# Division of the layer-0 outer products between the GpSimd and Vector engines (VECTOR_TILES schedule)

A Trainium2 kernel in raw Bass, reviewed for correctness before it was run.

## The reference

~~~python
import numpy as np
import jax
import jax.numpy as jnp
def _softmax(x, axis=-1):
    return jax.nn.softmax(x, axis=axis)
def _gelu(x):
    return jax.nn.gelu(x, approximate=True)
def _silu(x):
    return jax.nn.silu(x)
def _sigmoid(x):
    return jax.nn.sigmoid(x)
def _layernorm(x, axis=-1, eps=1e-05):
    m = jnp.mean(x, axis=axis, keepdims=True)
    v = jnp.var(x, axis=axis, keepdims=True)
    return (x - m) / jnp.sqrt(v + eps)
def _scatter_add(tgt, idx, src, axis=0):
    return tgt.at[idx].add(src)
def _segment_sum(src, seg, n):
    return jax.ops.segment_sum(src, seg, n)
kernel_name = 'mk_dlrm_tower_d1_rec_r8_2c91ea'
def setup_inputs(seed: int=0):
    np.random.seed(seed)
    _w = jnp.asarray
    def _rec_inputs():
        import jax
        import jax.numpy as jnp
        _tk = jax.random.key(seed)
        dense_ctx = jax.random.normal(jax.random.fold_in(_tk, 190), (1024, 16), jnp.float32)
        ids = jnp.stack([jax.random.randint(jax.random.fold_in(_tk, 200 + f), (1024,), 0, v, jnp.int32) for f, v in enumerate([1250, 125000, 1000, 125000, 1000, 12500, 1250, 1000, 1000, 125000, 1000, 1000, 1250, 125000, 1000, 12500, 125000, 1000, 1250, 125000, 12500, 1000, 1250, 12500, 12500, 125000, 1000, 1000, 1000, 1250, 12500, 12500])], axis=1)
        tbl_0 = 0.05 * jax.random.normal(jax.random.fold_in(_tk, 500 + 0), (1250, 16), jnp.float32)
        tbl_1 = 0.05 * jax.random.normal(jax.random.fold_in(_tk, 500 + 1), (125000, 16), jnp.float32)
        tbl_2 = 0.05 * jax.random.normal(jax.random.fold_in(_tk, 500 + 2), (1000, 16), jnp.float32)
        tbl_3 = 0.05 * jax.random.normal(jax.random.fold_in(_tk, 500 + 3), (125000, 16), jnp.float32)
        tbl_4 = 0.05 * jax.random.normal(jax.random.fold_in(_tk, 500 + 4), (1000, 16), jnp.float32)
        tbl_5 = 0.05 * jax.random.normal(jax.random.fold_in(_tk, 500 + 5), (12500, 16), jnp.float32)
        tbl_6 = 0.05 * jax.random.normal(jax.random.fold_in(_tk, 500 + 6), (1250, 16), jnp.float32)
        tbl_7 = 0.05 * jax.random.normal(jax.random.fold_in(_tk, 500 + 7), (1000, 16), jnp.float32)
        tbl_8 = 0.05 * jax.random.normal(jax.random.fold_in(_tk, 500 + 8), (1000, 16), jnp.float32)
        tbl_9 = 0.05 * jax.random.normal(jax.random.fold_in(_tk, 500 + 9), (125000, 16), jnp.float32)
        tbl_10 = 0.05 * jax.random.normal(jax.random.fold_in(_tk, 500 + 10), (1000, 16), jnp.float32)
        tbl_11 = 0.05 * jax.random.normal(jax.random.fold_in(_tk, 500 + 11), (1000, 16), jnp.float32)
        tbl_12 = 0.05 * jax.random.normal(jax.random.fold_in(_tk, 500 + 12), (1250, 16), jnp.float32)
        tbl_13 = 0.05 * jax.random.normal(jax.random.fold_in(_tk, 500 + 13), (125000, 16), jnp.float32)
        tbl_14 = 0.05 * jax.random.normal(jax.random.fold_in(_tk, 500 + 14), (1000, 16), jnp.float32)
        tbl_15 = 0.05 * jax.random.normal(jax.random.fold_in(_tk, 500 + 15), (12500, 16), jnp.float32)
        tbl_16 = 0.05 * jax.random.normal(jax.random.fold_in(_tk, 500 + 16), (125000, 16), jnp.float32)
        tbl_17 = 0.05 * jax.random.normal(jax.random.fold_in(_tk, 500 + 17), (1000, 16), jnp.float32)
        tbl_18 = 0.05 * jax.random.normal(jax.random.fold_in(_tk, 500 + 18), (1250, 16), jnp.float32)
        tbl_19 = 0.05 * jax.random.normal(jax.random.fold_in(_tk, 500 + 19), (125000, 16), jnp.float32)
        tbl_20 = 0.05 * jax.random.normal(jax.random.fold_in(_tk, 500 + 20), (12500, 16), jnp.float32)
        tbl_21 = 0.05 * jax.random.normal(jax.random.fold_in(_tk, 500 + 21), (1000, 16), jnp.float32)
        tbl_22 = 0.05 * jax.random.normal(jax.random.fold_in(_tk, 500 + 22), (1250, 16), jnp.float32)
        tbl_23 = 0.05 * jax.random.normal(jax.random.fold_in(_tk, 500 + 23), (12500, 16), jnp.float32)
        tbl_24 = 0.05 * jax.random.normal(jax.random.fold_in(_tk, 500 + 24), (12500, 16), jnp.float32)
        tbl_25 = 0.05 * jax.random.normal(jax.random.fold_in(_tk, 500 + 25), (125000, 16), jnp.float32)
        tbl_26 = 0.05 * jax.random.normal(jax.random.fold_in(_tk, 500 + 26), (1000, 16), jnp.float32)
        tbl_27 = 0.05 * jax.random.normal(jax.random.fold_in(_tk, 500 + 27), (1000, 16), jnp.float32)
        tbl_28 = 0.05 * jax.random.normal(jax.random.fold_in(_tk, 500 + 28), (1000, 16), jnp.float32)
        tbl_29 = 0.05 * jax.random.normal(jax.random.fold_in(_tk, 500 + 29), (1250, 16), jnp.float32)
        tbl_30 = 0.05 * jax.random.normal(jax.random.fold_in(_tk, 500 + 30), (12500, 16), jnp.float32)
        tbl_31 = 0.05 * jax.random.normal(jax.random.fold_in(_tk, 500 + 31), (12500, 16), jnp.float32)
        _rk = jax.random.fold_in(_tk, 7)
        W_top1 = 0.0693375 * jax.random.normal(jax.random.fold_in(_tk, 801), (208, 512), jnp.float32)
        W_top2 = 0.0441942 * jax.random.normal(jax.random.fold_in(_tk, 802), (512, 256), jnp.float32)
        W_top3 = 0.0625 * jax.random.normal(jax.random.fold_in(_tk, 803), (256, 1), jnp.float32)
        b_top1 = jnp.zeros((512,), jnp.float32)
        b_top2 = jnp.zeros((256,), jnp.float32)
        return (dense_ctx, ids, tbl_0, tbl_1, tbl_2, tbl_3, tbl_4, tbl_5, tbl_6, tbl_7, tbl_8, tbl_9, tbl_10, tbl_11, tbl_12, tbl_13, tbl_14, tbl_15, tbl_16, tbl_17, tbl_18, tbl_19, tbl_20, tbl_21, tbl_22, tbl_23, tbl_24, tbl_25, tbl_26, tbl_27, tbl_28, tbl_29, tbl_30, tbl_31, W_top1, b_top1, W_top2, b_top2, W_top3)
    dense_ctx, ids, tbl_0, tbl_1, tbl_2, tbl_3, tbl_4, tbl_5, tbl_6, tbl_7, tbl_8, tbl_9, tbl_10, tbl_11, tbl_12, tbl_13, tbl_14, tbl_15, tbl_16, tbl_17, tbl_18, tbl_19, tbl_20, tbl_21, tbl_22, tbl_23, tbl_24, tbl_25, tbl_26, tbl_27, tbl_28, tbl_29, tbl_30, tbl_31, W_top1, b_top1, W_top2, b_top2, W_top3 = _rec_inputs()
    def _L0_rec_setup():
        import jax, jax.numpy as jnp
        import numpy as np
        B, M, D = (2048, 32, 16)
        LAYERS = [64, 64, 64]
        key = jax.random.key(seed)
        ks = jax.random.split(key, 4)
        inp = {'embeddings': jax.random.normal(ks[0], (B, M, D), dtype=jnp.float32)}
        hk_1 = M
        for i, hk in enumerate(LAYERS):
            scale = (2.0 / (M * hk_1 + hk)) ** 0.5
            inp[f'W{i}'] = jax.random.normal(ks[i + 1], (M, hk_1, hk), dtype=jnp.float32) * scale
            hk_1 = hk
        return inp
    _L0_rec_all = _L0_rec_setup()
    _L0_rec_in = {k: v for k, v in _L0_rec_all.items() if k in ('W0', 'W1', 'W2')}
    del _L0_rec_all
    return {'dense_ctx': dense_ctx, 'ids': ids, 'tbl_0': tbl_0, 'tbl_1': tbl_1, 'tbl_2': tbl_2, 'tbl_3': tbl_3, 'tbl_4': tbl_4, 'tbl_5': tbl_5, 'tbl_6': tbl_6, 'tbl_7': tbl_7, 'tbl_8': tbl_8, 'tbl_9': tbl_9, 'tbl_10': tbl_10, 'tbl_11': tbl_11, 'tbl_12': tbl_12, 'tbl_13': tbl_13, 'tbl_14': tbl_14, 'tbl_15': tbl_15, 'tbl_16': tbl_16, 'tbl_17': tbl_17, 'tbl_18': tbl_18, 'tbl_19': tbl_19, 'tbl_20': tbl_20, 'tbl_21': tbl_21, 'tbl_22': tbl_22, 'tbl_23': tbl_23, 'tbl_24': tbl_24, 'tbl_25': tbl_25, 'tbl_26': tbl_26, 'tbl_27': tbl_27, 'tbl_28': tbl_28, 'tbl_29': tbl_29, 'tbl_30': tbl_30, 'tbl_31': tbl_31, 'W_top1': W_top1, 'b_top1': b_top1, 'W_top2': W_top2, 'b_top2': b_top2, 'W_top3': W_top3, 'L0_rec_W0': _L0_rec_in['W0'], 'L0_rec_W1': _L0_rec_in['W1'], 'L0_rec_W2': _L0_rec_in['W2']}
def reference(dense_ctx, ids, tbl_0, tbl_1, tbl_2, tbl_3, tbl_4, tbl_5, tbl_6, tbl_7, tbl_8, tbl_9, tbl_10, tbl_11, tbl_12, tbl_13, tbl_14, tbl_15, tbl_16, tbl_17, tbl_18, tbl_19, tbl_20, tbl_21, tbl_22, tbl_23, tbl_24, tbl_25, tbl_26, tbl_27, tbl_28, tbl_29, tbl_30, tbl_31, W_top1, b_top1, W_top2, b_top2, W_top3, L0_rec_W0, L0_rec_W1, L0_rec_W2):
    import jax
    import jax.numpy as jnp
    def _L0_rec_ref(embeddings, W0, W1, W2):
        import jax, jax.numpy as jnp
        import numpy as np
        B, M, D = (2048, 32, 16)
        LAYERS = [64, 64, 64]
        x0 = embeddings
        xk = x0
        outs = []
        for W in (W0, W1, W2):
            xk = jax.nn.relu(jnp.einsum('bmd,bhd,mhk->bkd', x0, xk, W))
            outs.append(jnp.sum(xk, axis=2))
        return jnp.concatenate(outs, axis=1)
    e = jnp.stack([tbl_0[ids[:, 0]], tbl_1[ids[:, 1]], tbl_2[ids[:, 2]], tbl_3[ids[:, 3]], tbl_4[ids[:, 4]], tbl_5[ids[:, 5]], tbl_6[ids[:, 6]], tbl_7[ids[:, 7]], tbl_8[ids[:, 8]], tbl_9[ids[:, 9]], tbl_10[ids[:, 10]], tbl_11[ids[:, 11]], tbl_12[ids[:, 12]], tbl_13[ids[:, 13]], tbl_14[ids[:, 14]], tbl_15[ids[:, 15]], tbl_16[ids[:, 16]], tbl_17[ids[:, 17]], tbl_18[ids[:, 18]], tbl_19[ids[:, 19]], tbl_20[ids[:, 20]], tbl_21[ids[:, 21]], tbl_22[ids[:, 22]], tbl_23[ids[:, 23]], tbl_24[ids[:, 24]], tbl_25[ids[:, 25]], tbl_26[ids[:, 26]], tbl_27[ids[:, 27]], tbl_28[ids[:, 28]], tbl_29[ids[:, 29]], tbl_30[ids[:, 30]], tbl_31[ids[:, 31]]], axis=1)
    z = _L0_rec_ref(e, L0_rec_W0, L0_rec_W1, L0_rec_W2)
    z = z.reshape(z.shape[0], -1)
    h = jnp.concatenate([z, dense_ctx], axis=1)
    h = jnp.maximum(h @ W_top1 + b_top1, 0.0)
    h = jnp.maximum(h @ W_top2 + b_top2, 0.0)
    y = h @ W_top3
    return y
_drawn_inputs = setup_inputs
def setup_inputs(seed=0):
    import zlib
    import numpy as np
    out = dict(_drawn_inputs(seed))
    spreads = {'b_top1': (0.0, 2.0), 'b_top2': (0.0, 0.8)}
    factors = {'tbl_0': 8.0,
     'tbl_1': 8.0,
     'tbl_2': 8.0,
     'tbl_3': 8.0,
     'tbl_4': 8.0,
     'tbl_5': 8.0,
     'tbl_6': 8.0,
     'tbl_7': 8.0,
     'tbl_8': 8.0,
     'tbl_9': 8.0,
     'tbl_10': 8.0,
     'tbl_11': 8.0,
     'tbl_12': 8.0,
     'tbl_13': 8.0,
     'tbl_14': 8.0,
     'tbl_15': 8.0,
     'tbl_16': 8.0,
     'tbl_17': 8.0,
     'tbl_18': 8.0,
     'tbl_19': 8.0,
     'tbl_20': 8.0,
     'tbl_21': 8.0,
     'tbl_22': 8.0,
     'tbl_23': 8.0,
     'tbl_24': 8.0,
     'tbl_25': 8.0,
     'tbl_26': 8.0,
     'tbl_27': 8.0,
     'tbl_28': 8.0,
     'tbl_29': 8.0,
     'tbl_30': 8.0,
     'tbl_31': 8.0,
     'L0_rec_W0': 3.688,
     'L0_rec_W1': 8.0,
     'L0_rec_W2': 8.0,
     'dense_ctx': 7.483}
    for name, (base, spread) in spreads.items():
        noise = np.random.default_rng([zlib.crc32(name.encode()), seed]).standard_normal(out[name].shape)
        drawn = base * np.exp(spread * noise) if base else spread * noise
        out[name] = jnp.asarray(drawn.astype(out[name].dtype))
    for name, factor in factors.items():
        out[name] = (out[name] * factor).astype(out[name].dtype)
    return out
~~~

## The kernel before

This version passed the check below.

~~~python
import concourse.bass as bass
from concourse import mybir
from contextlib import ExitStack
LAYER0_TILES = (0, 1, 2, 3, 4)
LAYER0_MATES = ((0, 16, 0), (16, 16, 67), (32, 16, 78), (48, 32, 11), (80, 16, 60), (96, 16, 67), (112, 16, 124))
VECTOR_TILES = {}
def cin_tower_kernel(nc, dense_t, ids, tables, w_top1, b_top1, w_top2, b_top2, w_top3,
                     w0_in, w0_swapped_in, w1_in, w2_in, y_out):
    fp32, i32 = mybir.dt.float32, mybir.dt.int32
    ALU, ACT = mybir.AluOpType, mybir.ActivationFunctionType
    P = 128
    BATCH, FIELDS = ids.shape
    EMB = tables[0].shape[1]
    HID = w1_in.shape[2]
    CTX = dense_t.shape[0]
    TOP1, TOP2 = w_top1.shape[1], w_top2.shape[1]
    BT = P
    TILES = BATCH // BT
    PAR = 2
    PERIODS = TILES * PAR
    HALF = 512
    N = 2 * HALF
    DH = HALF // BT
    QUAD = P // FIELDS
    ROWS = FIELDS * HID // P
    PAIRS = ROWS // 2
    L0 = len(LAYER0_TILES)
    RING0 = 4
    GROUPS = [(0, 4, 3), (4, 4, 2), (8, 2, 1), (10, 2, 1), (12, 2, 1), (14, 2, 1)]
    FIRST_SLOT = [sum(c * d for _, c, d in GROUPS[:g]) for g in range(len(GROUPS) + 1)]
    LISTS = 3
    AHEAD = 3
    RING = 3
    STEPS = 2 * ROWS
    L2_AT = ROWS
    NEXT_AT = ROWS - 2 * AHEAD
    YV = 96
    COPIES = P + ROWS
    FIELDS_AT = {(0, 18): 2}
    SUM0 = {}
    def at(step):
        return step // STEPS, step % STEPS
    for k, s in enumerate((4, 6, 8, 9, 9)):
        SUM0.setdefault((0, s), []).append((k, 1))
    for k, s in enumerate((34, 34, 36, 38, 39)):
        SUM0.setdefault(at(s), []).append((k, 2))
    for q in range(3, PERIODS):
        FIELDS_AT[q - 2, 2] = q
        for k, s in enumerate((33, 33, 33, 36, 36)):
            SUM0.setdefault(at((q - 2) * STEPS + s), []).append((k, q))
    TOWER = [(0, 2), (2, 2), (4, 2), (6, 1), (7, 1)]
    TOWER_AT = {(5, 8): (0, 0), (6, 8): (0, 1), (7, 8): (0, 2), (8, 8): (0, 3),
                (9, 8): (1, 0), (10, 8): (1, 1), (11, 8): (1, 2), (12, 8): (1, 3),
                (13, 8): (2, 0), (14, 8): (2, 1), (14, 14): (2, 2), (14, 20): (2, 3),
                (14, 26): (3, 0), (15, 2): (3, 1), (15, 6): (3, 2), (15, 10): (3, 3)}
    STAGES = 4
    def on_vector(q, k):
        return q < 2 or k in VECTOR_TILES
    def made_before(q, k, vector):
        return sum(on_vector(a, b) == vector for a in range(q + 1) for b in range(L0) if (a, b) < (q, k))
    def base(p):
        return AHEAD + 2 * PAIRS * p
    def pair_no(p, layer, u):
        if layer == 2:
            return base(p) + PAIRS + u - (AHEAD if p == PERIODS - 1 else 0)
        if u >= AHEAD:
            return base(p) + u - AHEAD
        return u if p == 0 else base(p - 1) + PAIRS - AHEAD + u
    def slot(q, t):
        g = max(g for g, group in enumerate(GROUPS) if group[0] <= t)
        first, count, depth = GROUPS[g]
        return FIRST_SLOT[g] + q % depth * count + t - first
    def landed(q, g):
        return q - 1 if g == 0 else q
    def wait_for(eng, sem, value):
        if value > 0:
            eng.wait_ge(sem, value)
    with ExitStack() as ctx:
        def sb(name, shape, dt=fp32):
            return ctx.enter_context(nc.sbuf_tensor(name, shape, dt))
        def ps(name, shape):
            return ctx.enter_context(nc.psum_tensor(name, shape, fp32))
        def sem(name):
            return ctx.enter_context(nc.semaphore(name))
        w0 = sb("w0", [P, L0, HID])
        w1 = sb("w1", [P, ROWS, HID])
        w2 = sb("w2", [P, ROWS, HID])
        t1a = sb("t1a", [P, TOP1])
        t1b = sb("t1b", [HID + CTX, TOP1])
        t2 = sb("t2", [P, TOP1 // P, TOP2])
        t3 = sb("t3", [P, TOP2 // P])
        b1 = sb("b1", [P, TOP1 // P])
        b2 = sb("b2", [P, TOP2 // P])
        ident = sb("ident", [P, P])
        idx = sb("idx", [P, TILES, FIELDS], i32)
        emb = [sb(f"emb{n}", [P, FIELDS * EMB]) for n in range(2)]
        rows = sb("rows", [P, FIRST_SLOT[-1], N])
        mates = sb("mates", [P, N])
        prod0 = sb("prod0", [P, RING0, N])
        prod = sb("prod", [P, RING, 2, N])
        zin12 = [sb(f"zin12{n}", [P, N]) for n in range(2)]
        zin3_field = sb("zin3_field", [HID + FIELDS, N])
        zin3, field = zin3_field[0:HID, :], zin3_field[HID:HID + FIELDS, :]
        adds = sb("adds", [P, HALF])
        half12 = sb("half12", [P, BT])
        half3 = sb("half3", [HID, BT])
        za = sb("za", [P, BATCH])
        zb_yv = sb("zb_yv", [P, BATCH])
        zb, yv = zb_yv[0:HID + CTX, :], zb_yv[YV:YV + 1, :]
        h1 = sb("h1", [P, TOP1 // P, 2 * BT])
        h2 = sb("h2", [P, TOP2 // P, 2 * BT])
        w0_swapped = h1[:, :, :].rearrange("p m b -> p (m b)")[:, 0:L0 * HID].rearrange("p (t k) -> p t k", k=HID)
        x = [ps(f"x{n}", [P, N]) for n in "ab"]
        acc = [ps(f"acc{n}", [P, HALF]) for n in "ab"]
        acc0 = ps("acc0", [P, HALF])
        spread = ps("spread", [P, HALF])
        tower = spread
        field_dram = nc.dram_tensor("field_dram", [LISTS, COPIES, N], fp32, kind="Internal").ap()
        s_w0, s_w0sum, s_w12 = sem("s_w0"), sem("s_w0sum"), sem("s_w12")
        s_top, s_idx, s_ctx = sem("s_top"), sem("s_idx"), sem("s_ctx")
        s_ident0, s_ident = sem("s_ident0"), sem("s_ident")
        s_gather = [sem(f"s_gather{n}") for n in range(2)]
        s_turned, s_field, s_listed = sem("s_turned"), sem("s_field"), sem("s_listed")
        s_mates = sem("s_mates")
        s_rows = [sem(f"s_rows{g}") for g in range(len(GROUPS))]
        s_first = [sem(f"s_first{t}") for t in range(2)]
        s_prod0v, s_prod0p = sem("s_prod0v"), sem("s_prod0p")
        s_prod, s_used = sem("s_prod"), sem("s_used")
        s_l0 = sem("s_l0")
        s_x1, s_x2 = sem("s_x1"), sem("s_x2")
        s_z1, s_z2, s_z3 = sem("s_z1"), sem("s_z2"), sem("s_z3")
        s_add12, s_add3 = sem("s_add12"), sem("s_add3")
        s_za, s_zb, s_last = sem("s_za"), sem("s_zb"), sem("s_last")
        s_tower, s_act, s_y = sem("s_tower"), sem("s_act"), sem("s_y")
        def tower_cols(g):
            first, count = TOWER[g]
            return slice(first * BT, (first + count) * BT)
        block = ctx.enter_context(nc.Block())
        @block.sync
        def _(sp):
            def list_fields(q):
                sp.wait_ge(s_field, q + 1)
                if q >= LISTS:
                    sp.wait_ge(s_prod, pair_no(q - LISTS, 1, PAIRS - 1) + 1)
                for start, count, m in ((0, 4, 0), (HID, 4, ROWS), (P, 1, 0)):
                    to = bass.AP(field_dram.tensor, (q % LISTS * COPIES + start) * N, [[N, ROWS], [ROWS * N, count], [1, N]])
                    part = bass.AP(zin3_field[:, :].tensor, (HID + m) * N, [[N, ROWS], [0, count], [1, N]])
                    sp.dma_start(to, part).then_inc(s_listed, 16)
                sp.wait_ge(s_listed, (q + 1) * 48)
            def mates_in(q):
                wait_for(sp, s_prod0v, made_before(q, 0, True))
                wait_for(sp, s_prod0p, made_before(q, 0, False))
                for first, count, copy in LAYER0_MATES:
                    sp.dma_start(mates[first:first + count, :],
                                 field_dram[q % LISTS, copy:copy + count, :]).then_inc(s_mates, 16)
            def spread_rows(q, t, count, done):
                part = bass.AP(field_dram.tensor, (q % LISTS * COPIES + t) * N, [[N, P], [1, count * N]])
                to = slot(q, t)
                sp.dma_start(rows[:, to:to + count, :], part).then_inc(done, 16)
            def rows_in(q, g):
                t, count, depth = GROUPS[g]
                if q >= depth:
                    sp.wait_ge(s_prod, pair_no(q - depth, 2, (t + count) // 2 - 1) + 1)
                wait_for(sp, s_rows[g], landed(q, g) * 16)
                spread_rows(q, t, count, s_rows[g])
            sp.dma_start(idx[:, :, :], ids.rearrange("(i b) f -> b i f", b=BT)).then_inc(s_idx, 16)
            sp.dma_start(w0[:, :, :], w0_in).then_inc(s_w0, 16)
            sp.dma_start(w0_swapped, w0_swapped_in).then_inc(s_w0, 16)
            for w, w_in in ((w1, w1_in), (w2, w2_in)):
                sp.dma_start(w[:, :, :], w_in).then_inc(s_w12, 16)
            sp.dma_start(t1a[:, :], w_top1[0:P, :]).then_inc(s_top, 16)
            sp.dma_start(t1b[:, :], w_top1[P:, :]).then_inc(s_top, 16)
            sp.dma_start(t2[:, :, :], w_top2.rearrange("(t p) n -> p t n", p=P)).then_inc(s_top, 16)
            sp.dma_start(t3[:, :], w_top3.rearrange("(t p) o -> p (t o)", p=P),
                         allow_slow_non_contiguous=True).then_inc(s_top, 16)
            sp.dma_start(b1[:, :], b_top1.rearrange("(t p) -> p t", p=P),
                         allow_slow_non_contiguous=True).then_inc(s_top, 16)
            sp.dma_start(b2[:, :], b_top2.rearrange("(t p) -> p t", p=P),
                         allow_slow_non_contiguous=True).then_inc(s_top, 16)
            sp.dma_start(zb[HID:HID + CTX, :], dense_t).then_inc(s_ctx, 16)
            list_fields(0)
            mates_in(0)
            for h in range(2):
                spread_rows(0, 2 * h, 2, s_first[h])
            rows_in(0, 1)
            list_fields(1)
            mates_in(1)
            rows_in(1, 0)
            rows_in(0, 2)
            rows_in(1, 1)
            for g in range(3, len(GROUPS)):
                rows_in(0, g)
            stored = 0
            def store(g):
                sp.wait_ge(s_act, (g + 1) * STAGES)
                sp.dma_start(y_out[tower_cols(g), :].rearrange("b o -> o b"), yv[:, tower_cols(g)]).then_inc(s_y, 16)
            for p in range(PERIODS):
                if p + 2 < PERIODS:
                    list_fields(p + 2)
                    mates_in(p + 2)
                    rows_in(p + 2, 0)
                    rows_in(p + 2, 1)
                if p + 1 < PERIODS:
                    for g in range(2, len(GROUPS)):
                        rows_in(p + 1, g)
                if p in (8, 12, 14):
                    store(stored)
                    stored += 1
            for g in range(stored, len(TOWER)):
                store(g)
            sp.wait_ge(s_y, len(TOWER) * 16)
        @block.gpsimd
        def _(pool):
            nc.gpsimd.memset(ident[:, :], 0.0).then_inc(s_ident0, 1)
            pool.wait_ge(s_ident0, 1)
            nc.gpsimd.affine_select(out=ident[:, :], in_=ident[:, :], compare_op=ALU.not_equal, fill=1.0,
                                    base=0, pattern=[[-1, P]], channel_multiplier=1).then_inc(s_ident, 1)
            def gather(i, fields):
                wait_for(pool, s_turned, (i - 1) * PAR)
                for f in fields:
                    pool.indirect_dma_start(
                        out=emb[i % 2][:, f * EMB:(f + 1) * EMB], out_offset=None, in_=tables[f],
                        in_offset=bass.IndirectOffsetOnAxis(ap=idx[:, i, f:f + 1], axis=0)
                    ).then_inc(s_gather[i % 2], 16)
            def product0(q, k):
                t = LAYER0_TILES[k]
                if k == 0:
                    pool.drain()
                    pool.wait_ge(s_mates, (q + 1) * len(LAYER0_MATES) * 16)
                if t in (0, 4):
                    pool.wait_ge(s_rows[t // 4], (landed(q, t // 4) + 1) * 16)
                wait_for(pool, s_l0, q * L0 + k - RING0 + 1)
                nc.gpsimd.tensor_tensor(prod0[:, (q * L0 + k) % RING0, :], rows[:, slot(q, t), :], mates[:, :],
                                        ALU.mult).then_inc(s_prod0p, 1)
            def sum_d(p, z, tmp, half, out, add, done):
                Q = HALF // 2
                n = (p // 2) * 5 + 2 * (p % 2)
                nc.gpsimd.tensor_tensor(tmp[:, 0:HALF], z[:, 0:HALF], z[:, HALF:N], ALU.add).then_inc(add, 1)
                pool.wait_ge(add, n + 1)
                nc.gpsimd.tensor_tensor(tmp[:, 0:Q], tmp[:, 0:Q], tmp[:, Q:HALF], ALU.add).then_inc(add, 1)
                pool.wait_ge(add, n + 2)
                a, b = tmp[:, 0:BT], tmp[:, BT:Q]
                if p % 2 == 0:
                    nc.gpsimd.tensor_tensor(half[:, :], a, b, ALU.add).then_inc(done, 1)
                else:
                    nc.gpsimd.tensor_tensor(tmp[:, 0:BT], a, b, ALU.add).then_inc(add, 1)
                    pool.wait_ge(add, n + 3)
                    pool.wait_ge(done, p)
                    i = p // 2
                    nc.gpsimd.tensor_tensor(out[:, i * BT:(i + 1) * BT], tmp[:, 0:BT], half[:, :],
                                            ALU.add).then_inc(done, 1)
            def sum12(p):
                pool.drain()
                pool.wait_ge(s_z1, p + 1)
                pool.wait_ge(s_z2, p + 1)
                wait_for(pool, s_za, p)
                sum_d(p, zin12[p % 2][:, :], adds, half12, za, s_add12, s_za)
            def sum3(p):
                pool.drain()
                pool.wait_ge(s_z3, p + 1)
                wait_for(pool, s_zb, p)
                sum_d(p, zin3[:, :], adds[0:HID, :], half3, zb[0:HID, :], s_add3, s_zb)
            pool.wait_ge(s_idx, 16)
            gather(0, range(FIELDS))
            gather(1, range(FIELDS))
            for p in range(PERIODS):
                i = p // 2 + 2
                if p > 0:
                    sum3(p - 1)
                if i < TILES:
                    gather(i, range((p % 2) * FIELDS // 2, (p % 2 + 1) * FIELDS // 2))
                made = [k for k in range(L0) if p + 2 < PERIODS and not on_vector(p + 2, k)]
                for k in made[:RING0]:
                    product0(p + 2, k)
                sum12(p)
                for k in made[RING0:]:
                    product0(p + 2, k)
        @block.vector
        def _(dve):
            dve.wait_ge(s_w0, 32)
            nc.vector.tensor_tensor(w0[:, :, :], w0[:, :, :], w0_swapped, ALU.add).then_inc(s_w0sum, 1)
            def product0(q, k):
                t = LAYER0_TILES[k]
                if k == min(k for k in range(L0) if on_vector(q, k)):
                    dve.wait_ge(s_mates, (q + 1) * len(LAYER0_MATES) * 16)
                if q == 0 and t < 4:
                    dve.wait_ge(s_first[t // 2], 16)
                else:
                    dve.wait_ge(s_rows[t // 4], (landed(q, t // 4) + 1) * 16)
                wait_for(dve, s_l0, q * L0 + k - RING0 + 1)
                nc.vector.tensor_tensor(prod0[:, (q * L0 + k) % RING0, :], rows[:, slot(q, t), :], mates[:, :],
                                        ALU.mult).then_inc(s_prod0v, 1)
            def outer(p, layer, u):
                n = pair_no(p, layer, u)
                t = 2 * u
                if layer == 1:
                    if p == 0 and t < GROUPS[0][1]:
                        dve.wait_ge(s_first[u], 16)
                    else:
                        for g, (start, _, _) in enumerate(GROUPS):
                            if t == start:
                                dve.wait_ge(s_rows[g], (landed(p, g) + 1) * 16)
                if u == 0:
                    if layer == 1:
                        dve.wait_ge(s_x1, p + 1)
                    else:
                        dve.wait_ge(s_x2, p + 1)
                wait_for(dve, s_used, n - RING + 1)
                at = slot(p, t)
                xs = x[p % PAR][:, :].rearrange("q (o n) -> q o n", o=1).to_broadcast([P, 2, N])
                nc.vector.tensor_tensor(prod[:, n % RING, :, :], rows[:, at:at + 2, :], xs, ALU.mult).then_inc(s_prod, 1)
            for k in range(L0):
                product0(0, k)
            for u in range(AHEAD):
                outer(0, 1, u)
            for p in range(PERIODS):
                for u in range(AHEAD, PAIRS):
                    outer(p, 1, u)
                    if p == 0:
                        product0(1, u - AHEAD)
                if p + 1 < PERIODS:
                    for u in range(AHEAD):
                        outer(p + 1, 1, u)
                for u in range(PAIRS):
                    outer(p, 2, u)
                    for k in VECTOR_TILES:
                        if p + 2 < PERIODS and u == VECTOR_TILES[k]:
                            product0(p + 2, k)
            dve.wait_ge(s_z3, PERIODS)
            nc.vector.tensor_reduce(prod0[0:HID, 0, 0:BT], zin3[:, :].rearrange("k (d b) -> k b d", b=BT),
                                    mybir.AxisListType.X, ALU.add).then_inc(s_last, 1)
            dve.wait_ge(s_last, 1)
            dve.wait_ge(s_zb, PERIODS - 1)
            nc.vector.tensor_tensor(zb[0:HID, BATCH - BT:BATCH], prod0[0:HID, 0, 0:BT], half3[:, :], ALU.add).then_inc(s_zb, 1)
        @block.tensor
        def _(pe):
            def turn_fields(q, towers):
                wait_for(pe, s_field, q)
                wait_for(pe, s_act, towers)
                i = q // PAR
                if q % PAR == 0:
                    pe.wait_ge(s_gather[i % 2], (i // 2 + 1) * FIELDS * 16)
                by_d = emb[i % 2][:, :].rearrange("b (m d) -> b d m", d=EMB)
                for d in range(2 * DH):
                    part = slice(d % QUAD * FIELDS, (d % QUAD + 1) * FIELDS)
                    mm = nc.tensor.matmul(spread[part, d // QUAD * BT:(d // QUAD + 1) * BT],
                                          by_d[:, (q % PAR) * 2 * DH + d, :], ident[:, :], start=True, stop=True)
                mm.then_inc(s_turned, 1)
            def contract(to, w, operand, first, last):
                for c in range(2):
                    mm = nc.tensor.matmul(to[c * HID:(c + 1) * HID, :], w, operand[:, c * HALF:(c + 1) * HALF],
                                          start=first, stop=last)
                return mm
            def layer0(k, q):
                if on_vector(q, k):
                    pe.wait_ge(s_prod0v, made_before(q, k, True) + 1)
                else:
                    pe.wait_ge(s_prod0p, made_before(q, k, False) + 1)
                if k == 0:
                    wait_for(pe, s_z1, q)
                contract(acc0, w0[:, k, :], prod0[:, (q * L0 + k) % RING0, :], k == 0, k == L0 - 1).then_inc(s_l0, 1)
            def outer(p, layer, u, half):
                n = pair_no(p, layer, u)
                t = 2 * u + half
                if half == 0:
                    pe.wait_ge(s_prod, n + 1)
                if t == 0:
                    if layer == 1:
                        wait_for(pe, s_z3, p - 1)
                    else:
                        pe.wait_ge(s_z2, p + 1)
                mm = contract(acc[p % PAR], (w1 if layer == 1 else w2)[:, t, :], prod[:, n % RING, half, :],
                              t == 0, t == ROWS - 1)
                if half == 1:
                    mm.then_inc(s_used, 1)
            def tower_step(g, stage, fields):
                first, count = TOWER[g]
                width = count * BT
                cols = tower_cols(g)
                wait_for(pe, s_act, g * STAGES + stage)
                pe.wait_ge(s_field, fields)
                if stage == 0:
                    pe.wait_ge(s_za, (first + count) * PAR)
                    pe.wait_ge(s_zb, (first + count) * PAR)
                if stage < 2:
                    for j in range(2):
                        m = slice((2 * stage + j) * P, (2 * stage + j + 1) * P)
                        to = tower[:, j * width:(j + 1) * width]
                        nc.tensor.matmul(to, t1a[:, m], za[:, cols], start=True, stop=False)
                        mm = nc.tensor.matmul(to, t1b[:, m], zb[:, cols], start=False, stop=True)
                if stage == 2:
                    for j in range(TOP2 // P):
                        for k in range(TOP1 // P):
                            mm = nc.tensor.matmul(tower[:, j * width:(j + 1) * width], t2[:, k, j * P:(j + 1) * P],
                                                  h1[:, k, 0:width], start=(k == 0), stop=(k == TOP1 // P - 1))
                if stage == 3:
                    for k in range(TOP2 // P):
                        mm = nc.tensor.matmul(tower[0:1, 0:width], t3[:, k:k + 1], h2[:, k, 0:width],
                                              start=(k == 0), stop=(k == TOP2 // P - 1))
                mm.then_inc(s_tower, 1)
            pe.wait_ge(s_ident, 1)
            turn_fields(0, 0)
            turn_fields(1, 0)
            pe.wait_ge(s_w0sum, 1)
            for k in range(L0):
                layer0(k, 0)
            pe.wait_ge(s_w12, 32)
            pe.wait_ge(s_top, 6 * 16)
            pe.wait_ge(s_ctx, 16)
            for u in range(AHEAD):
                for half in range(2):
                    outer(0, 1, u, half)
            towers, turned = 0, 2
            for p in range(PERIODS):
                for s in range(STEPS):
                    if s < NEXT_AT:
                        outer(p, 1, AHEAD + s // 2, s % 2)
                    elif s < L2_AT:
                        if p + 1 < PERIODS:
                            outer(p + 1, 1, (s - NEXT_AT) // 2, s % 2)
                    else:
                        outer(p, 2, (s - L2_AT) // 2, s % 2)
                    if (p, s) in FIELDS_AT:
                        turn_fields(FIELDS_AT[p, s], towers)
                        turned += 1
                    for k, q in SUM0.get((p, s), []):
                        layer0(k, q)
                    if (p, s) in TOWER_AT:
                        g, stage = TOWER_AT[p, s]
                        tower_step(g, stage, turned)
                        towers += 1
            for stage in range(STAGES):
                tower_step(len(TOWER) - 1, stage, turned)
        @block.scalar
        def _(act):
            def fields_out(q):
                act.wait_ge(s_turned, q + 1)
                wait_for(act, s_listed, q * 48)
                by_d = field[:, :].rearrange("m (g d b) -> m g d b", d=QUAD, b=BT)
                turned = spread[:, 0:2 * BT].rearrange("q (g b) -> q g b", b=BT)
                for d in range(QUAD):
                    last = nc.scalar.activation(by_d[:, :, d, :], turned[d * FIELDS:(d + 1) * FIELDS, :, :], ACT.Copy)
                last.then_inc(s_field, 1)
            def relu_twice(to, src, done):
                for c in range(2):
                    for h in range(2):
                        last = nc.scalar.activation(to[h * HID:(h + 1) * HID, c * HALF:(c + 1) * HALF],
                                                    src[c * HID:(c + 1) * HID, :], ACT.Relu)
                last.then_inc(done, 1)
            def relu_once(to, src, done):
                for c in range(2):
                    last = nc.scalar.activation(to[:, c * HALF:(c + 1) * HALF], src[c * HID:(c + 1) * HID, :], ACT.Relu)
                last.then_inc(done, 1)
            def relu1(q):
                act.wait_ge(s_l0, (q + 1) * L0)
                if q >= PAR:
                    act.wait_ge(s_prod, pair_no(q - PAR, 2, PAIRS - 1) + 1)
                    act.wait_ge(s_za, q - 1)
                relu_twice(x[q % PAR], acc0, s_x1)
                relu_once(zin12[q % PAR][0:HID, :], acc0, s_z1)
            def relu2(p):
                act.wait_ge(s_used, pair_no(p, 1, PAIRS - 1) + 1)
                relu_twice(x[p % PAR], acc[p % PAR], s_x2)
                relu_once(zin12[p % PAR][HID:P, :], acc[p % PAR], s_z2)
            def relu3(p):
                act.wait_ge(s_used, pair_no(p, 2, PAIRS - 1) + 1)
                wait_for(act, s_zb, p)
                relu_once(zin3, acc[p % PAR], s_z3)
            def tower_step(g, stage):
                width = TOWER[g][1] * BT
                act.wait_ge(s_tower, g * STAGES + stage + 1)
                if stage < 2:
                    for j in range(2):
                        m = 2 * stage + j
                        done = nc.scalar.activation(h1[:, m, 0:width], tower[:, j * width:(j + 1) * width], ACT.Relu,
                                                    bias=b1[:, m:m + 1])
                if stage == 2:
                    for j in range(TOP2 // P):
                        done = nc.scalar.activation(h2[:, j, 0:width], tower[:, j * width:(j + 1) * width], ACT.Relu,
                                                    bias=b2[:, j:j + 1])
                if stage == 3:
                    done = nc.scalar.activation(yv[:, tower_cols(g)], tower[0:1, 0:width], ACT.Copy)
                done.then_inc(s_act, 1)
            fields_out(0)
            fields_out(1)
            relu1(0)
            act.wait_ge(s_top, 6 * 16)
            for p in range(PERIODS):
                for s in range(STEPS):
                    if s == 0 and p > 0:
                        relu3(p - 1)
                    if s == NEXT_AT:
                        relu2(p)
                    if (p, s) in FIELDS_AT:
                        fields_out(FIELDS_AT[p, s])
                    for k, q in SUM0.get((p, s), []):
                        if k == L0 - 1:
                            relu1(q)
                    if (p, s) in TOWER_AT:
                        tower_step(*TOWER_AT[p, s])
            relu3(PERIODS - 1)
            for stage in range(STAGES):
                tower_step(len(TOWER) - 1, stage)
def kernel(**inputs):
    import numpy as np
    import concourse.bacc as bacc
    from concourse.bass_utils import run_bass_kernel_spmd
    nc = bacc.Bacc("TRN2", target_bir_lowering=False, num_devices=1)
    given = dict(inputs)
    given["dense_t"] = np.asarray(given.pop("dense_ctx")).T
    p, t = np.arange(128)[:, None], np.arange(16)[None, :]
    m, h = (p + t) % 16 + 16 * ((p + t) // 64 % 2), p % 64 + 0 * t
    for name in ("L0_rec_W1", "L0_rec_W2"):
        given[name] = np.asarray(given[name])[m, h]
    mate = np.concatenate([np.arange(copy, copy + count) for _, count, copy in LAYER0_MATES])
    mate = mate % 16 + 16 * (mate // 64 % 2)
    w0 = np.asarray(given.pop("L0_rec_W0"))
    given["w0"], given["w0_swapped"] = np.zeros((2, 128, len(LAYER0_TILES), w0.shape[2]), w0.dtype)
    seen = set()
    for k, tile in enumerate(LAYER0_TILES):
        for q in range(128):
            a, b = mate[q], m[q, tile]
            if (a, b) not in seen:
                given["w0"][q, k] = w0[a, b]
                if a != b:
                    given["w0_swapped"][q, k] = w0[b, a]
                seen |= {(a, b), (b, a)}
    assert len(seen) == w0.shape[0] * w0.shape[1]
    arrays, aps = {}, {}
    for name, value in given.items():
        a = np.ascontiguousarray(value)
        arrays[f"in_{name}"] = a
        aps[name] = nc.dram_tensor(f"in_{name}", a.shape, mybir.dt.from_np(a.dtype), kind="ExternalInput").ap()
    batch, fields = inputs["ids"].shape
    y = nc.dram_tensor("out_y", (batch, 1), mybir.dt.float32, kind="ExternalOutput").ap()
    cin_tower_kernel(nc, aps["dense_t"], aps["ids"], [aps[f"tbl_{f}"] for f in range(fields)],
                     aps["W_top1"], aps["b_top1"], aps["W_top2"], aps["b_top2"], aps["W_top3"],
                     aps["w0"], aps["w0_swapped"], aps["L0_rec_W1"], aps["L0_rec_W2"], y)
    return run_bass_kernel_spmd(nc, [arrays], core_ids=[0]).results[0]["out_y"]
~~~

## The change

From period 2 on, GpSimd makes all five layer-0 products of each period, besides the gathers and the depth sums. The change moves product tile 4 of each later period to the Vector engine. It is issued there two periods ahead, after the third layer-2 pair, so that GpSimd's load per period falls. The existing helpers `on_vector` and `made_before` rebalance the two product semaphores, so only the schedule table is edited.

~~~diff
--- before.py
+++ after.py
@@ -2,9 +2,9 @@
 from concourse import mybir
 from contextlib import ExitStack
 LAYER0_TILES = (0, 1, 2, 3, 4)
 LAYER0_MATES = ((0, 16, 0), (16, 16, 67), (32, 16, 78), (48, 32, 11), (80, 16, 60), (96, 16, 67), (112, 16, 124))
-VECTOR_TILES = {}
+VECTOR_TILES = {4: 2}
 def cin_tower_kernel(nc, dense_t, ids, tables, w_top1, b_top1, w_top2, b_top2, w_top3,
                      w0_in, w0_swapped_in, w1_in, w2_in, y_out):
     fp32, i32 = mybir.dt.float32, mybir.dt.int32
     ALU, ACT = mybir.AluOpType, mybir.ActivationFunctionType
~~~

## The check

The check is the build for the chip, then a run in the instruction-level simulator with its race detector on. The run must end, and the outputs must be finite and agree with the reference within bounds. The ways it can end:

A. it passes
B. a data race: two accesses to the same memory (SBUF, PSUM or DRAM) that nothing orders, a PSUM bank conflict among them
C. a semaphore race: a wait that different increments can meet, or an increment or clear that is not ordered with a wait and can change what the wait sees
D. deadlock or hang: instructions wait on each other for ever, whether the build finds the cycle, the simulator stops, or the run times out
E. NaN or inf turns up in an output or on the way
F. wrong values: finite, but they differ from the reference by more than the check allows
G. a read of memory that was never written or still holds another tile's data, or an access out of bounds
H. the build refuses the kernel: no space, an operand or instruction that the hardware rules do not allow, or a check of the builder such as low-precision accumulation
I. the chip stops the program with an error

## The review, before the run

With `VECTOR_TILES = {4: 2}`, `on_vector(q, 4)` is true for every q. GpSimd makes k = 0..3 for q >= 2, and Vector makes k = 4.

**Counts of `s_prod0v` and `s_prod0p`: safe.** Each semaphore has one producer engine. `made_before(2, 4, True)` is 10, so `layer0(4, 2)` waits for 11, which is exactly Vector's eleventh product. For q = 3, `mates_in` waits for 11 on Vector and 4 on GpSimd, so both readers of `mates` are covered.

**GpSimd side: safe.** `made[:RING0]` is now all four tiles and `made[RING0:]` is empty. The waits on `s_l0` for q = 2 are 7, 8, 9 and 10. PE reaches 10 by step 9 of period 0. The skipped `t == 4` wait is no longer needed there, because tiles 0..3 all lie in group 0.

**`mates` for Vector: safe.** `min(...)` is 4 for q >= 2, so `product0` waits for `s_mates` at `(q + 1) * 7 * 16`. For q = 2 that needs `turn_fields(2)` at PE step (0, 18), which needs only layer-2 pairs 0 and 1. The copies land.

**Position of the new call: the least trusted place.** Vector runs `outer(0, 2, 0..2)`, then `product0(2, 4)`, and only then `outer(0, 2, 3)`. Up to that point `s_prod` has 3 + 5 + 3 + 3 = 14 increments.

*Row wait.* `product0(2, 4)` executes `dve.wait_ge(s_rows[t // 4], (landed(q, t // 4) + 1) * 16)`, which is `s_rows[1] >= 48`.
- The third increment of 16 comes from `rows_in(2, 1)` on the sync queue.
- Group 1 is `(4, 4, 2)`, depth 2. Before reusing the slot, `rows_in` waits `s_prod >= pair_no(0, 2, 3) + 1`.
- `base(0)` is 3, so `pair_no(0, 2, 3)` is 3 + 8 + 3 = 14 and the wait is for 15.
- The fifteenth increment is `outer(0, 2, 3)`, which stands behind the blocked wait in Vector's own stream.
- Sync waits for Vector and Vector waits for sync.

*Ring wait.* A second cycle stands behind the first. The next wait is `s_l0 >= 2*5 + 4 - 4 + 1 = 11`, meaning `layer0(0, 2)` has finished and freed its `prod0` slot.
- `SUM0` places that contraction at `at(34)`, which is PE step (1, 2).
- PE must first pass step (0, 22), where `outer(0, 2, 3, 0)` waits for `s_prod >= 15`.
- `s_l0` stays at 10 and `s_prod` at 14.
- Even with the rows present, Vector and PE would block each other.

Moving the call to u = 3 or later in the same period would break the first cycle but not the second. `layer0(0, p + 2)` is in period p + 1 for every p, after all layer-2 pairs of period p. In the earlier arrangement GpSimd made k = 4 after `sum12(p)`. Its wait on `s_l0` did not hold up the Vector pairs that PE needed.

**Other engines.** Scalar's `relu3(0)` needs the end of layer 2. GpSimd's `sum3(0)` needs `s_z3`. Neither can supply the missing increment.

**Data safety up to the stop.**
- For q = 2, GpSimd writes ring slots 2, 3, 0 and 1, each after the PE read it waits for.
- Vector never reaches its write to slot 2, which would have been guarded by `s_l0 >= 11`.
- PSUM use is unchanged.
- Shapes, dtypes, the weight packing and the SBUF size do not change, so a build refusal or a numeric fault has nothing to rest on.

A: 2%, B: 2%, C: 1%, D: 93%, E: 0%, F: 1%, G: 0%, H: 1%, I: 0%.

Forecast: D

## The result

The version deadlocked.

~~~text
DeadlockException: Deadlock detected!
simulate(): machine quiescent with 45 timeline(s) still parked — deadlock:
  core 0 I-115: parked on SemWait { wait: SyncWait { sync_type: semaphore, id: 124, ant_name: Some("s_prod"), wait_mode: sem_ge_imm, wait_value: Some(15), wait_reg: None }, receive_overhead_ns: 0 }
  core 0 I-1901: parked on SemWait { wait: SyncWait { sync_type: semaphore, id: 115, ant_name: Some("s_rows1"), wait_mode: sem_ge_imm, wait_value: Some(48), wait_reg: None }, receive_overhead_ns: 11 }
  core 0 I-2699: parked on DeviceAcquire { device: Engine { engine: PE, component: WAIT_STAGE }, role: OTHER, parts: DeviceParts { mask: 65535, mode: 0 } }
  core 0 I-2699: parked on SemWait { wait: SyncWait { sync_type: semaphore, id: 124, ant_name: Some("s_prod"), wait_mode: sem_ge_imm, wait_value: Some(15), wait_reg: None }, receive_overhead_ns: 29 }
  core 0 I-2700: parked on DeviceAcquire { device: Engine { engine: PE, component: WAIT_STAGE }, role: OTHER, parts: DeviceParts { mask: 65535, mode: 0 } }
  core 0 I-2701: parked on DeviceAcquire { device: Engine { engine: PE, component: WAIT_STAGE }, role: OTHER, parts: DeviceParts { mask: 65535, mode: 0 } }
  core 0 I-2702: parked on DeviceAcquire { device: Engine { engine: PE, component: WAIT_STAGE }, role: OTHER, parts: DeviceParts { mask: 65535, mode: 0 } }
  core 0 I-2704: parked on DeviceAcquire { device: Engine { engine: PE, component: WAIT_STAGE }, role: OTHER, parts: DeviceParts { mask: 65535, mode: 0 } }
  core 0 I-2705: parked on DeviceAcquire { device: Engine { engine: PE, component: WAIT_STAGE }, role: OTHER, parts: DeviceParts { mask: 65535, mode: 0 } }
  core 0 I-2706: parked on DeviceAcquire { device: Engine { engine: PE, component: WAIT_STAGE }, role: OTHER, parts: DeviceParts { mask: 65535, mode: 0 } }
  core 0 I-2707: parked on DeviceAcquire { device: Engine { engine: PE, component: WAIT_STAGE }, role: OTHER, parts: DeviceParts { mask: 65535, mode: 0 } }
  core 0 I-2709: parked on DeviceAcquire { device: Engine { engine: PE, component: ISSUE_QUEUE }, role: OTHER, parts: DeviceParts { mask: 65535, mode: 0 } }
  core 0 I-4473: parked on SemWait { wait: SyncWait { sync_type: semaphore, id: 125, ant_name: Some("s_used"), wait_mode: sem_ge_imm, wait_value: Some(19), wait_reg: None }, receive_overhead_ns: 8 }
  core 0 I-4474: parked on DeviceAcquire { device: Engine { engine: Activation, component: WAIT_STAGE }, role: OTHER, parts: DeviceParts { mask: 65535, mode: 0 } }
[cut]
~~~

## The repair

A later version passed the same check. Against the failing version:

~~~diff
--- before.py
+++ after.py
@@ -3,7 +3,7 @@
 from contextlib import ExitStack
 LAYER0_TILES = (0, 1, 2, 3, 4)
 LAYER0_MATES = ((0, 16, 0), (16, 16, 67), (32, 16, 78), (48, 32, 11), (80, 16, 60), (96, 16, 67), (112, 16, 124))
-VECTOR_TILES = {4: 2}
+VECTOR_TILES = {0: 1}
 def cin_tower_kernel(nc, dense_t, ids, tables, w_top1, b_top1, w_top2, b_top2, w_top3,
                      w0_in, w0_swapped_in, w1_in, w2_in, y_out):
     fp32, i32 = mybir.dt.float32, mybir.dt.int32
@@ -224,10 +224,11 @@
                     ).then_inc(s_gather[i % 2], 16)
             def product0(q, k):
                 t = LAYER0_TILES[k]
-                if k == 0:
+                first = k == min(k for k in range(L0) if not on_vector(q, k))
+                if first:
                     pool.drain()
                     pool.wait_ge(s_mates, (q + 1) * len(LAYER0_MATES) * 16)
-                if t in (0, 4):
+                if first or t == 4:
                     pool.wait_ge(s_rows[t // 4], (landed(q, t // 4) + 1) * 16)
                 wait_for(pool, s_l0, q * L0 + k - RING0 + 1)
                 nc.gpsimd.tensor_tensor(prod0[:, (q * L0 + k) % RING0, :], rows[:, slot(q, t), :], mates[:, :],
~~~

## Which parts matter

Each of these was run through the same check:

- only the part of the repair at lines 6 to 6 (from `VECTOR_TILES = {4: 2}`) of the failing version: read memory that it had not written, or went out of bounds ("RuntimeError: Attempt to read data for sbuf tensor rows (id: 19) accessed memory that's uninitialized")
- only the part of the repair at lines 227 to 230 (from `if k == 0:`) of the failing version: deadlocked, as before

## Why

**The fault.** `VECTOR_TILES = {4: 2}` puts `product0(2, 4)` into the Vector stream of period 0, after `outer(0, 2, 2)` and before `outer(0, 2, 3)`. The row wait inside that product can be met only after `outer(0, 2, 3)`.

**Vector, in code order.** Before the new call it issues 3 pairs `outer(0, 1, 0..2)`, 5 pairs `outer(0, 1, 3..7)`, 3 pairs `outer(1, 1, 0..2)` and 3 pairs `outer(0, 2, 0..2)`. That is 14 increments of `s_prod`. Then `dve.wait_ge(s_rows[t // 4], (landed(q, t // 4) + 1) * 16)` with q = 2 and t = 4 waits for `s_rows[1]` to reach 48. `outer(0, 2, 3)`, the fifteenth increment, stands behind this wait.

**Sync, in code order.** In its trip p = 0 it runs `list_fields(2)`, `mates_in(2)`, `rows_in(2, 0)` and `rows_in(2, 1)`. Group 1 is `(4, 4, 2)`, so q = 2 takes the branch `sp.wait_ge(s_prod, pair_no(q - depth, 2, (t + count) // 2 - 1) + 1)`. `pair_no(0, 2, 3)` is 3 + 8 + 3 = 14, so the wait is for 15. The DMA that brings `s_rows[1]` from 32 to 48 stands behind it.

Sync is thus before its DMA and waits for Vector's fifteenth pair. Vector is before that pair and waits for Sync's DMA.

**The tool's lines.** The values match. I-115 waits for `s_prod` at 15, as `rows_in(2, 1)` does. I-1901 waits for `s_rows1` at 48, as `product0(2, 4)` does. On PE, I-2699 waits for `s_prod` at 15, which is `outer(0, 2, 3, 0)` at step (0, 22). I-4473 waits for `s_used` at 19, which is `relu3(0)`. The last two are victims; they do not close this cycle.

**A second cycle behind the first.** With the rows present, the next wait is `s_l0` at 2·5 + 4 − 4 + 1 = 11. That is `layer0(0, 2)`, which PE runs at (1, 2), after steps that need Vector pairs still behind the product. The simulator never got that far. By the code, moving the call to u = 3 to 7 would still block; this was not run. At u = 7 the pair that PE lacks is `outer(1, 1, 3)` at step (1, 0).

**The repair.** `VECTOR_TILES = {0: 1}` removes the cycle.
- Tile 0 lies in group 0, `(0, 4, 3)`. At q = 2 the test `if q >= depth:` is false, so `rows_in(2, 0)` waits for no pair.
- For q = 3, `rows_in(3, 0)` needs `s_prod` at 13, from a period already finished.
- The ring wait for `product0(2, 0)` is `s_l0` at 7, which PE reaches at (0, 6).
- The mates need `turn_fields(2)` at (0, 18). That needs pair `outer(0, 2, 1)`, which is issued just before the product at u = 1.

Tile 4 stays on GpSimd, where its waits do not stand in front of the Vector pairs that they need. No wait is weakened, so this is a cure.

The GpSimd lines have no part in the deadlock: alone, they deadlocked as before, since with `{4: 2}` the first GpSimd tile is still 0. They are needed once tile 0 leaves GpSimd. With the old `if k == 0:` and `if t in (0, 4):`, `product0(2, 1)` waits neither for `s_mates` nor for `s_rows[0]`. It can read `rows` slot 9 (2·4 + 1) before `rows_in(2, 0)` first fills it. The run of line 6 alone failed with an uninitialised read of `rows`.

**Not settled.** The list of parked timelines is cut, and the lines for I-115 and I-1901 name no engine. Their assignment rests on the wait values and the code.

## On a chip

It would hang on the chip too: the cycle consists of ordinary semaphore waits in in-order engine streams, and nothing outside Sync and Vector can supply the missing increments. This rests on the code and on the Trainium skill, "Debugging Trainium Hangs", which names an unsatisfiable set of semaphore waits as a usual cause of a kernel hang; no chip run is shown.

## The review in hindsight

The review forecast D and named the cycle the simulator found. The deciding step was "The fifteenth increment is `outer(0, 2, 3)`, which stands behind the blocked wait in Vector's own stream." It came from counting 14 increments up to the new call and comparing them with `pair_no(0, 2, 3) + 1` = 15 in `rows_in(2, 1)`. Both 15 and 48 stand in the tool's message.

The review also followed the next wait, `s_l0` at 11, and so saw that a later position in the same period would not help.

One small flaw lies there. The reason given, that `layer0(0, p + 2)` comes "after all layer-2 pairs of period p", closes the cycle up to u = 6, not at u = 7. At u = 7 all those pairs are already issued. PE is then held by `outer(p + 1, 1, 3)` at step (p + 1, 0), which Vector issues after the product. The conclusion stands.

## What to carry to other kernels

When work moves into another engine's in-order stream, take every wait that comes with it and find the increment that meets it. Then check that no producer of that increment depends on something later in the same stream. For a buffer with a limited depth, follow the refill: its own wait for the old contents may name the very instruction that the moved work now stands in front of. Also look at the engine the work left, because a wait tied to the first item by a literal such as `k == 0` disappears when that item moves away.
